# A change to a kernel

A Trainium2 kernel in raw Bass. Each change is traced through the code before it is run; then its result is given, and at the end why.

## The inputs

From the reference program:

~~~python
kernel_name = 'mk_seq_postln_d4_jaxref_r8_7db9e2'
~~~

The reference program's inputs, by name, type and shape:

~~~text
L0_attn_x: float32 [16, 256, 128]
L0_attn_wq_w: float32 [128, 128]
L0_attn_wq_b: float32 [128]
L0_attn_wk_w: float32 [128, 128]
L0_attn_wk_b: float32 [128]
L0_attn_wv_w: float32 [128, 128]
L0_attn_wv_b: float32 [128]
L0_attn_wo_w: float32 [128, 128]
L0_attn_wo_b: float32 [128]
L0_ffn_gate_w: float32 [128, 8]
L0_ffn_gate_b: float32 [8]
L0_ffn_w1: float32 [8, 128, 512]
L0_ffn_b1: float32 [8, 512]
L0_ffn_w2: float32 [8, 512, 128]
L0_ffn_b2: float32 [8, 128]
L1_attn_W_q: float32 [128, 128]
L1_attn_W_dkv: float32 [128, 32]
L1_attn_W_uk: float32 [32, 128]
L1_attn_W_uv: float32 [32, 128]
L1_attn_W_o: float32 [128, 128]
L1_attn_ln_gamma: float32 [32]
L1_attn_ln_beta: float32 [32]
L1_ffn_W_r: float32 [128, 128]
L1_ffn_W_k: float32 [128, 128]
L1_ffn_W_v: float32 [128, 128]
L1_ffn_mu_r: float32 [128]
L1_ffn_mu_k: float32 [128]
L2_attn_bv_q: float32 [16, 8]
L2_attn_bv_k: float32 [16, 8]
L2_attn_bv_v: float32 [16, 8]
L2_ffn_Wg: float32 [128, 8]
L2_ffn_W1: float32 [8, 128, 256]
L2_ffn_b1: float32 [8, 256]
L2_ffn_W2: float32 [8, 256, 128]
L2_ffn_b2: float32 [8, 128]
L3_attn_w_qkv: float32 [384, 128]
L3_attn_b_qkv: float32 [384]
L3_attn_w_o: float32 [128, 128]
L3_attn_b_o: float32 [128]
L3_ffn_W1: float32 [128, 512]
L3_ffn_b1: float32 [512]
L3_ffn_W2: float32 [512, 128]
L3_ffn_b2: float32 [128]
~~~

## The kernel

This version passes the check below. Parts that the changes do not touch are left out, as marked.

~~~python
from contextlib import ExitStack
import numpy as np
import concourse.bass as bass
from concourse import mybir
F32 = mybir.dt.float32
F32R = mybir.dt.float32r
BF16 = mybir.dt.bfloat16
ALU = mybir.AluOpType
ACT = mybir.ActivationFunctionType
AX = mybir.AxisListType
P = 128
B = 16
T = 2
# ... lines 14 to 25 left out
EARLY = 14
# ... lines 27 to 65 left out
        self.S = ctx.enter_context(nc.psum_tensor("S", [P, 2, 2, 512], F32))
# ... lines 67 to 347 left out
        def out_transposes(s, has_front, last=False):
# ... lines 349 to 366 left out
        def output(s, par, last=False):
# ... lines 368 to 736 left out
                    dve.wait_ge(e["add"].sem, e["add"].at(s - 1))
# ... lines 738 to 757 left out
                   .then_inc(e["add"].sem, 1)
                dve.wait_ge(e["add"].sem, e["add"].at(s))
# ... lines 760 to 833 left out
class SoftAttention:
    def __init__(self, c, name, kind, layer, w, select):
# ... lines 836 to 843 left out
        self.experts_after = self.experts_first = None
# ... lines 845 to 847 left out
        self.first, self.last = -3, B
# ... lines 849 to 852 left out
    def pool(self, pool):
# ... lines 854 to 859 left out
            pool.tensor_tensor(c.xres[:], c.X[:, s], w["bo2"][:].unsqueeze(1).broadcast_to((P, T, P)), ALU.add)\
                .then_inc(e["xres"].sem, 1)
        def causal(s, n):
            pool.wait_ge(e["probs"].sem, e["probs"].at(s, n + 1))
            if n % 3 < 2:
                block = c.probs[:, n].rearrange("p b (g t) q -> p (b g) t q", t=T)[:, :, 0, :]
                heads = G
            else:
                block, heads = c.probs[:, n].rearrange("p b g q -> p (b g) q"), 2 * G
            pool.affine_select(block, block, [[0, heads], [1, P]], ALU.is_ge, 0.0, base=0, channel_multiplier=-1)\
                .then_inc(e["sel"].sem, 1)
        def latent_rows(s):
            pool.wait_ge(e["lmv"].sem, e["lmv"].at(s))
            pool.tensor_tensor(w["lve"][:], w["lmv"][:, :, 1], c.eps[:], ALU.add).then_inc(e["lve"].sem, 1)
            pool.wait_ge(e["lve"].sem, e["lve"].at(s))
            pool.tensor_tensor(w["lrstd"][:], w["lve"][:], c.minus_half[:], ALU.pow).then_inc(e["lrstd"].sem, 1)
            pool.wait_ge(e["lrstd"].sem, e["lrstd"].at(s))
            if s > 0:
                pool.wait_ge(e["latt_ps"].sem, e["latt_ps"].at(s - 1))
            for t in range(T):
                pool.tensor_scalar(w["z"][:, t, 0:LAT], w["lat"][:, t, :], w["lmv"][:, t, 0:1], w["lrstd"][:, t:t + 1],
                                   ALU.subtract, ALU.mult).then_inc(e["z"].sem, 1)
        def norm(s):
            norm_rstd(c, e, pool, s)
            pool.wait_ge(e["rstd"].sem, e["rstd"].at(s))
            for t in range(T):
                pool.tensor_scalar(c.X[:, s, t, :], c.res[:, t, :], c.mv[:, t, 0:1], c.rstd[:, t:t + 1],
                                   ALU.subtract, ALU.mult).then_inc(e["x"].sem, 1)
        for k in range(self.first, self.last + 1):
            for j in range(6):
                if self.select and self.live(k):
                    causal(k, j)
                if j == 0 and self.experts_first and k < 0:
                    self.experts_first.pool_gathers(pool, k + 3)
                if j == 0 and self.live(k - 1):
                    residual_rows(k - 1)
# ... lines 896 to 903 stand in the diff
    def pe(self, pe):
        c, e, w, latent = self.c, self.e, self.w, self.kind == "latent"
        def fold():
            if latent:
                for n, weight in enumerate((w["uk"][:, 0, :], w["uk"][:, 1, :], w["uv"][:])):
                    mm = pe.matmul(c.O[:, 1, n:n + 1], weight, w["betac"][:], start=True, stop=True)
                mm.then_inc(self.fold_ps, 1)
                pe.wait_ge(self.fold, 5)
            else:
                pe.wait_ge(self.fold, 1)
            pe.matmul(c.O[:, 1, P:2 * P], w["column"][:], w["wo"][:], start=True, stop=True).then_inc(self.fold_ps, 1)
            pe.wait_ge(self.fold, self.folds)
        def x_transposes(s):
            if s == 2 and self.rest:
                pe.wait_ge(self.rest[0], self.rest[1])
            if latent:
                bank = c.O[:, 1]
                first = self.experts_first.e["x"]
                pe.wait_ge(first.sem, first.at(s))
                if s > 0:
                    pe.wait_ge(e["v"].sem, e["v"].at(s - 1))
            else:
                bank = c.A[:, 0]
                if s > 0:
                    pe.wait_ge(e["ks"].sem, e["ks"].at(s - 1))
            for t in range(T):
                mm = pe.transpose(bank[:, t * P:(t + 1) * P], c.X[:, s, t, :], c.ident[:])
            mm.then_inc(e["xt_ps"].sem, 1)
        def latent_rows(s):
            pe.wait_ge(e["xt"].sem, e["xt"].at(s))
            for t in range(T):
                mm = pe.matmul(c.O[:, 1, t * LAT:(t + 1) * LAT], c.xT[:, t * P:(t + 1) * P], w["dkv"][:], start=True, stop=True)
            mm.then_inc(e["lat_ps"].sem, 1)
        def latent_transposes(s):
            pe.wait_ge(e["z"].sem, e["z"].at(s))
            if s > 0:
# ... lines 940 to 1083 left out
            mm.then_inc(e["out_ps"].sem, 1)
        fold()
        for k in range(self.first, self.last + 1):
            for j in range(6):
                s, n = self.pass1_of(k, j)
                if self.live(s):
                    pass1(s, n)
                if self.live(k):
                    pass2(k, j)
                if j == 0:
                    if self.live(k + 2):
                        values(k + 2)
                    if self.live(k - 1):
                        weighted(k - 1, 1)
                elif j == 1:
                    if self.live(k - 1):
                        out_transposes(k - 1)
                    if latent and self.live(k + 3):
                        x_transposes(k + 3)
                        latent_rows(k + 3)
                elif j == 2:
                    if self.live(k - 1):
                        ctx_transposes(k - 1)
                    if self.live(k + 2):
                        stack(k + 2, 0)
                elif j == 3:
                    if self.live(k - 1):
                        output(k - 1)
                    if self.live(k + 2):
                        stack(k + 2, 1)
                elif j == 4:
                    if self.live(k):
                        weighted(k, 0)
                    if self.live(k + 3):
                        (latent_transposes if latent else x_transposes)(k + 3)
                else:
                    if self.live(k + 3):
# ... lines 1121 to 1128 stand in the diff
            act.wait_ge(e["xt_ps"].sem, e["xt_ps"].at(s))
            if s > 0:
                act.wait_ge(e["proj_ps"].sem, e["proj_ps"].at(s - 1))
                if not latent:
                    act.wait_ge(e["v_ps"].sem, e["v_ps"].at(s - 1))
            act.copy(c.xT[:], c.O[:, 1, 0:L] if latent else c.A[:, 0, 0:L]).then_inc(e["xt"].sem, 1)
        def latent_copy(s):
            act.wait_ge(e["lat_ps"].sem, e["lat_ps"].at(s))
            if s > 0:
                act.wait_ge(e["z"].sem, e["z"].at(s - 1))
            act.copy(w["lat"][:].rearrange("p t i -> p (t i)"), c.O[:, 1, 0:T * LAT]).then_inc(e["latc"].sem, 1)
        def latent_T_copy(s):
            act.wait_ge(e["latt_ps"].sem, e["latt_ps"].at(s))
            if s > 0:
                act.wait_ge(e["proj_ps"].sem, e["proj_ps"].at(s - 1))
                act.wait_ge(e["v_ps"].sem, e["v_ps"].at(s - 1))
            act.copy(w["latT"][:], c.A[:, 0, 0:L]).then_inc(e["latt"].sem, 1)
        def v_copy(s):
            act.wait_ge(e["v_ps"].sem, e["v_ps"].at(s))
            if s >= 3:
                act.wait_ge(e["pv"].sem, e["pv"].at(s - 3))
            act.copy(c.V[:, s % 3, :, :, 0:HD], c.O[:, 1, 0:L].rearrange("p (t h d) -> p t h d", t=T, d=HD))\
                .then_inc(e["v"].sem, 1)
        def round_hi(s):
            act.wait_ge(e["rot"].sem, e["rot"].at(s))
            if s > 0:
                act.wait_ge(e["kst_ps"].sem, e["kst_ps"].at(s - 1))
                act.wait_ge(e["lo"].sem, e["lo"].at(s - 1))
            act.copy(c.hi[:], c.rot[:]).then_inc(e["hi"].sem, 1)
        def q_copy(s):
            act.wait_ge(e["qst_ps"].sem, e["qst_ps"].at(s))
            if s >= 2:
                act.wait_ge(e["qm"].sem, e["qm"].at(s - 2))
            act.copy(c.QS[:, s % 2].rearrange("p g l -> p (g l)"), c.A[:].rearrange("p b n -> p (b n)")).then_inc(e["qs"].sem, 1)
        def k_copy(s):
            act.wait_ge(e["kst_ps"].sem, e["kst_ps"].at(s))
# ... lines 1165 to 1173 left out
                .then_inc(e["probs"].sem, 1)
        def o_copy(s, pr):
            act.wait_ge(e["pv"].sem, e["pv"].at(s, pr + 1))
            if s > 0:
                act.wait_ge(e["ctx_ps"].sem, e["ctx_ps"].at(s - 1))
            act.copy(c.OT[:, 2 * pr:2 * pr + 2].rearrange("p r l -> p (r l)"), c.O[:, 0]).then_inc(e["ot"].sem, 1)
        def ctx_copy(s):
            act.wait_ge(e["ctxt_ps"].sem, e["ctxt_ps"].at(s))
            if s > 0:
                act.wait_ge(e["out_ps"].sem, e["out_ps"].at(s - 1))
            act.copy(c.ctxT[:], c.O[:, 1, 0:L]).then_inc(e["ctxt"].sem, 1)
        for k in range(self.first, self.last + 1):
            for j in range(6):
                if j == 1 and self.live(k - 1):
                    o_copy(k - 1, 1)
                if self.live(k):
                    weights(k, j)
                if j == 0:
                    if self.live(k + 2):
                        v_copy(k + 2)
                elif j == 1:
                    if self.live(k + 2):
                        round_hi(k + 2)
                    if latent and self.live(k + 3):
                        x_copy(k + 3)
                        latent_copy(k + 3)
                elif j == 2:
                    if self.live(k - 1):
                        ctx_copy(k - 1)
                    if self.live(k + 2):
                        q_copy(k + 2)
                elif j == 3:
                    if self.live(k + 2):
                        k_copy(k + 2)
                elif j == 4:
                    if self.live(k):
# ... lines 1210 to 1221 stand in the diff
            if latent:
                dve.memset(w["z"][:], 0.0).then_inc(self.fold, 1)
                dve.tensor_scalar(w["ukf"][0:LAT].rearrange("p s d -> p (s d)"), w["uk"][:].rearrange("p s d -> p (s d)"),
                                  w["gammac"][:], None, ALU.mult).then_inc(self.fold, 1)
                dve.tensor_scalar(w["uvf"][0:LAT], w["uv"][:], w["gammac"][:], None, ALU.mult).then_inc(self.fold, 1)
                dve.wait_ge(self.fold_ps, 1)
                dve.tensor_copy(w["bqk"][:, :, 1], c.O[:, 1, 0:2]).then_inc(self.fold, 1)
                dve.tensor_scalar(w["column"][:], c.ones[:], c.O[:, 1, 2:3], None, ALU.mult).then_inc(self.fold, 1)
                dve.wait_ge(self.fold_ps, 2)
                dve.tensor_copy(w["bo2"][:], c.O[:, 1, P:2 * P]).then_inc(self.fold, 1)
            else:
                dve.tensor_scalar(w["column"][:], c.ones[:], w["bvc"][:], None, ALU.mult).then_inc(self.fold, 1)
                dve.wait_ge(self.fold_ps, 1)
                dve.tensor_tensor(w["bo2"][:], c.O[:, 1, P:2 * P], w["bo"][:], ALU.add).then_inc(self.fold, 1)
            dve.wait_ge(self.fold, self.folds)
        def latent_stats(s):
            dve.wait_ge(e["latc"].sem, e["latc"].at(s))
            for t in range(T):
                dve.bn_stats(w["lstats"][:, t, :], w["lat"][:, t, :]).then_inc(e["lbn"].sem, 1)
            if s > 0:
                dve.wait_ge(e["z"].sem, e["z"].at(s - 1))
            for t in range(T):
                dve.wait_ge(e["lbn"].sem, e["lbn"].at(s, t + 1))
                dve.bn_aggr(w["lmv"][:, t, :], w["lstats"][:, t, :]).then_inc(e["lmv"].sem, 1)
        def products(s, sw):
            if sw == 0 and s > 0:
                dve.wait_ge(e["rot"].sem, e["rot"].at(s - 1))
            dve.wait_ge(e["proj_ps"].sem, e["proj_ps"].at(s, sw + 1))
            for j in range(2):
                dve.scalar_tensor_tensor(c.t12[:, sw, j, :], c.A[:, sw, j * L:(j + 1) * L], w["bqk"][:, sw, j:j + 1],
                                         c.trig[:, self.layer, sw, :], ALU.add, ALU.mult).then_inc(e["t12"].sem, 1)
        def rotate(s):
            dve.wait_ge(e["t12"].sem, e["t12"].at(s))
            if s > 0:
                dve.wait_ge(e["lo"].sem, e["lo"].at(s - 1))
                dve.wait_ge(e["hi"].sem, e["hi"].at(s - 1))
# ... lines 1258 to 1301 left out
                out = c.ctx_sb[:, t, :].rearrange("p (g r d) -> p r g d", g=G, r=G)
                dve.tensor_tensor(out, sums, c.rinv[:, t].unsqueeze(3).broadcast_to((P, G, G, HD)), ALU.mult)\
                    .then_inc(e["ctx"].sem, 1)
        def residual(s):
            dve.wait_ge(e["out_ps"].sem, e["out_ps"].at(s))
            dve.wait_ge(e["xres"].sem, e["xres"].at(s))
            if s > 0:
                dve.wait_ge(e["x"].sem, e["x"].at(s - 1))
            dve.tensor_tensor(c.res[:], c.O[:, 1, 0:L].rearrange("p (t d) -> p t d", t=T), c.xres[:], ALU.add)\
                .then_inc(e["res"].sem, 1)
            norm_stats(c, e, dve, s)
        fold()
        for k in range(self.first, self.last + 1):
            for j in range(6):
                s, n = self.pass1_of(k, j)
                if self.live(s):
                    row_max(s, n)
                if j == 0:
                    if self.live(k + 2):
                        products(k + 2, 1)
                        rotate(k + 2)
                elif j == 1:
                    if self.live(k + 2):
                        round_lo(k + 2)
                    if self.live(k - 1):
                        context(k - 1)
                elif j == 2:
                    if latent and self.live(k + 3):
                        latent_stats(k + 3)
                elif j == 3:
                    if self.live(k - 1):
                        residual(k - 1)
                elif j == 4:
                    if self.live(k + 1):
                        max_columns(k + 1)
                else:
                    if self.live(k + 1):
# ... lines 1339 to 1346 stand in the diff
                    self.experts_first.dve_feed(dve, k + 4)
class ChannelMix:
    def __init__(self, c, name, w):
        self.c, self.w = c, w
        self.e = c.events(zero=1, xin=1, xt_ps=1, xt=1, mixed=2, xk=1, xr=1, k_ps=1, relu=1, act=1,
                          r_ps=1, v_ps=1, gate=1, gated=1, xres=1, **LN_EVENTS)
    def banks(self, par):
        c = self.c
        return [c.S[:, 0, 0], c.S[:, 0, 1], c.S[:, 1, 0], c.S[:, 1, 1]] if par else \
               [c.A[:, 0], c.A[:, 1], c.O[:, 0], c.O[:, 1]]
    def pool(self, pool):
        c, e = self.c, self.e
        def tail(s, par):
            if begun(s - 1):
                count = held(pool, e["res"].at(s - 1))
                pool.wait_ge(c.made, 1)
                pool.wait_ge(e["res"].sem, count)
            pool.tensor_copy(c.xres[:], c.X[:, s]).then_inc(e["xres"].sem, 1)
            norm_rstd(c, e, pool, s)
        def step(k, par, has_tail, has_front):
            if has_tail:
                tail(k - 1, 1 - par)
        pipeline(pool, lambda s, par: None, step, tail)
    def pe(self, pe):
        c, e, w = self.c, self.e, self.w
        def front(s, par):
            pe.wait_ge(e["xin"].sem, e["xin"].at(s))
            if begun(s - 2):
                pe.wait_ge(e["xt"].sem, e["xt"].at(s - 2))
            for t in range(T):
                mm = pe.transpose(self.banks(par)[0][:, t * P:(t + 1) * P], c.xin[:, par, t, :], c.ident[:])
            mm.then_inc(e["xt_ps"].sem, 1)
        def middle(s, par):
            xT, k, r, v = self.banks(par)
            pe.wait_ge(e["xk"].sem, e["xk"].at(s))
            if begun(s - 2):
                pe.wait_ge(e["relu"].sem, e["relu"].at(s - 2))
            pe.matmul(k[:, 0:L], w["wk"][:], w["xk"][:, par], start=True, stop=True).then_inc(e["k_ps"].sem, 1)
            pe.wait_ge(e["xr"].sem, e["xr"].at(s))
            if begun(s - 2):
                pe.wait_ge(e["gate"].sem, e["gate"].at(s - 2))
# ... lines 1388 to 1405 left out
    def act(self, act):
# ... lines 1407 to 1418 left out
        def middle(s, par):
# ... lines 1420 to 1430 left out
            act.activation(w["tanh"][:, par], self.banks(par)[2][:, 0:L], ACT.Tanh, scale=0.5).then_inc(e["gate"].sem, 1)
# ... lines 1432 to 1436 left out
    def dve(self, dve):
# ... lines 1438 to 1458 left out
        def tail(s, par):
            dve.wait_ge(e["v_ps"].sem, e["v_ps"].at(s))
            dve.wait_ge(e["gate"].sem, e["gate"].at(s))
# ... lines 1462 to 1740 left out
class Experts:
    def __init__(self, c, name, layer, w):
# ... lines 1743 to 1747 left out
        self.e = c.events(xin=1, xt_ps=1, xt=1, lg_ps=1, d=1, ex=1, gate=self.NG, sc=1, z=T, z_ps=1, zT=1,
# ... lines 1749 to 1798 left out
    def pe(self, pe):
        c, e, w, NJ = self.c, self.e, self.w, self.NJ
        def front(s, par, n):
# ... lines 1802 to 1809 left out
            elif n == 1:
# ... lines 1811 to 1814 left out
                for t in range(T):
                    mm = pe.matmul(c.A[:, 1, t * NE:(t + 1) * NE], xT[:, t * P:(t + 1) * P], w["gate"][:],
# ... lines 1817 to 1937 left out
    def dve(self, dve):
# ... lines 1939 to 1941 left out
        def gate(s, par, part):
            n = (0, 2, 5, 9, 13, 17)[part]
            def link(ins):
                nonlocal n
                n += 1
                ins.then_inc(e["gate"].sem, 1)
                count = held(dve, e["gate"].at(s, n))
                dve.wait_ge(c.made, 1)
                dve.wait_ge(e["gate"].sem, count)
# ... lines 1951 to 2055 left out
        def front(s, par):
            for part in range(6):
                gate(s, par, part)
            low(s, par)
            start_sum(s)
        def step(k, par, has_tail, has_front):
            for x in range(NE):
                if self.ND:
                    relu(k, x)
                if has_front and 2 <= x <= 6:
                    gate(k + 1, 1 - par, x - 2)
                if x > 0:
                    add(k, par, x - 1)
                if has_front and x == 6:
                    gate(k + 1, 1 - par, 5)
# ... lines 2071 to 2079 left out
class Routed:
# ... lines 2081 to 2083 left out
    def __init__(self, c, name, layer, w):
# ... lines 2085 to 2088 left out
        self.NT = (B * L + NE * (self.SLOTS - 1)) // self.SLOTS
        self.e = c.events(**{"res": 1, "bn": 2, "mv": 2, "ve": 2, "rstd": 1, "nmr": 1, "x": 2})
        names = ("xt_ps", "xt", "lg", "gate", "ex", "rank_ps", "za", "scat", "tx_ps", "hi", "lo", "whi", "wlo",
                 "w2c", "h_ps", "ha", "hd", "y_ps", "yg", "out0", "out1", "got0", "got1", "got2", "got3")
        self.s = {n: c.sem(f"{name}_{n}") for n in names + tuple(f"in{k}" for k in range(self.ROWS_AHEAD))}
        nc = c.nc
        self.rows = nc.dram_tensor(f"{name}_rows", [self.NT * self.SLOTS, P], F32, kind="Internal").ap()
        self.made = nc.dram_tensor(f"{name}_made", [self.NT * self.SLOTS, P], F32, kind="Internal").ap()
        self.LOGITS, self.CHOSEN, self.WEIGHT, self.SLOT = (3, 44), (24, 65), (26, 67), (41, 91)
        self.TILES = 98
        self.xT = [c.rot[:].rearrange("p j l -> p (j l)"), c.xin[:].rearrange("p a t d -> p (a t d)")]
        self.before = self.ready = self.cleared = None
    def columns(self, part):
        return (0, EARLY * T) if part == 0 else (EARLY * T, B * T)
    def z(self, n):
        return self.w["z"][n // (T * B // 2)][:, n // T % (B // 2), n % T, :]
    def scatter(self, pool, first, last):
        s, w = self.s, self.w
        for n in range(first, last):
            pool.wait_ge(s["za"], n + 1)
            pool.indirect_dma_start(self.rows, bass.IndirectOffsetOnAxis(w["sli"][:, n:n + 1], 0), self.z(n), None)\
                .then_inc(s["scat"], 16)
    def pool_early(self, pool, first, last):
        pool.wait_ge(self.cleared, 16)
        pool.wait_ge(self.s["gate"], self.SLOT[0])
        self.scatter(pool, first, last)
    def pool(self, pool):
        c, s, w, e = self.c, self.s, self.w, self.e
        n2 = self.NJ * P
        def fetch(j):
            par = j % 2
            x = pool.value_load(w["te"][0:1, j:j + 1], min_val=0, max_val=NE - 1)
            if j >= 2:
                pool.wait_ge(s["y_ps"], j - 1)
                pool.wait_ge(s["ha"], (j - 1) * self.NA)
                pool.wait_ge(s["hd"], (j - 1) * self.NA)
                pool.wait_ge(s["yg"], j - 1)
# ... lines 2126 to 2131 stand in the diff
        pool.wait_ge(s["gate"], self.TILES)
        for j in range(self.NT):
            fetch(j)
        pool.wait_ge(s["out0"], 16 * ((self.NT + 1) // 2))
        pool.wait_ge(s["out1"], 16 * (self.NT // 2))
        for q in range(4):
            self.gather(pool, q)
        self.scales(pool, 0)
        self.scales(pool, 1)
    def gather(self, pool, q):
        s, w, e = self.s, self.w, self.e
        if q >= 4:
            pool.wait_ge(e["res"].sem, e["res"].at(q - 4))
        for t in range(T):
            pool.indirect_dma_start(w["yt"][:, q % 4, t, :], None, self.made,
                                    bass.IndirectOffsetOnAxis(w["sli"][:, 2 * q + t:2 * q + t + 1], 0))\
                .then_inc(s[f"got{q % 4}"], 16)
    def scales(self, pool, g):
        w, e = self.w, self.e
        first, last = self.FED[g]
        at, count = slice(T * first, T * last), last - first
        n = T * count
        pool.wait_ge(e["mv"].sem, e["mv"].at(last - 1))
        pool.tensor_tensor(w["ves"][:, at], w["mvs"][:, at, 1], w["epss"][:, 0:n], ALU.add).then_inc(e["ve"].sem, count)
        pool.tensor_tensor(w["minus"][:, at], w["zeros"][:, 0:n], w["mvs"][:, at, 0], ALU.subtract).then_inc(e["ve"].sem, count)
        pool.wait_ge(e["ve"].sem, e["ve"].at(last - 1))
        pool.tensor_tensor(w["rstds"][:, at], w["ves"][:, at], w["halves"][:, 0:n], ALU.pow).then_inc(e["rstd"].sem, count)
        pool.wait_ge(e["rstd"].sem, e["rstd"].at(last - 1))
        pool.tensor_tensor(w["nmr"][:, at], w["minus"][:, at], w["rstds"][:, at], ALU.mult).then_inc(e["nmr"].sem, count)
    def pool_gathers(self, pool, step):
        for q in range(4 * step + 4, 4 * step + 8):
            self.gather(pool, q)
        self.scales(pool, step + 2)
    def pool_feed(self, pool, step):
        if step == 2:
            self.scales(pool, 5)
    def sync(self, sp):
        s, w = self.s, self.w
        def load(j):
            if j >= self.ROWS_AHEAD:
                sp.wait_ge(s["tx_ps"], j - self.ROWS_AHEAD + 1)
            sp.dma_start(w["rows"][:, j % self.ROWS_AHEAD].rearrange("p (t d) -> p t d", t=T),
                         self.rows[j * self.SLOTS:(j + 1) * self.SLOTS].rearrange("(t p) d -> p t d", t=T))\
              .then_inc(s[f"in{j % self.ROWS_AHEAD}"], 16)
        def store(j):
            sp.wait_ge(s["yg"], j + 1)
            sp.dma_start(self.made[j * self.SLOTS:(j + 1) * self.SLOTS].rearrange("(t p) d -> p t d", t=T), w["yg"][j % 2])\
              .then_inc(s[f"out{j % 2}"], 16)
        sp.wait_ge(s["scat"], 16 * B * T)
        for j in range(self.ROWS_AHEAD):
            load(j)
        for j in range(self.NT):
            store(j)
            if j + self.ROWS_AHEAD < self.NT:
                load(j + self.ROWS_AHEAD)
    def pair_transposes(self, pe, p):
        c, s = self.c, self.s
        if p < EARLY // 2:
            x, rmax = self.before.e["x"], self.before.e["rmax"]
            pe.wait_ge(x.sem, x.at(2 * p + 1))
            pe.wait_ge(rmax.sem, rmax.at(B - 1))
            bank = c.S[:, 0, 0]
            if p > 0:
                pe.wait_ge(s["xt"], p)
        else:
            bank = c.S[:, 1, 0]
        for n in range(2 * T):
            mm = pe.transpose(bank[:, n * P:(n + 1) * P], c.X[:, 2 * p + n // T, n % T, :], c.ident[:])
        mm.then_inc(s["xt_ps"], 1)
    def pair_logits(self, pe, p):
        c, s, w = self.c, self.s, self.w
        pe.wait_ge(s["xt"], p + 1)
        for i in range(2 * T):
            n = 2 * T * p + i
            mm = pe.matmul(c.S[:, 0, 1, n * NE:(n + 1) * NE], self.xT[p % 2][:, i * P:(i + 1) * P], w["gate"][:],
                           start=True, stop=True)
        mm.then_inc(s["lg"], 1)
    def ranks(self, pe, part):
        c, s, w = self.c, self.s, self.w
        first, last = self.columns(part)
        bank, chosen = c.S[:, part, part], w["ohb"][:, first * NE:last * NE]
        width = (last - first) * NE
        pe.wait_ge(s["gate"], self.CHOSEN[part])
        pe.matmul(bank[:, 0:width], w["earlier"][:], chosen, start=True, stop=True)
        pe.matmul(bank[:, L:L + width], w["ones_b"][:], chosen, start=True, stop=True).then_inc(s["rank_ps"], 1)
    def pe_early(self, pe, j):
        if j == 0:
            pe.wait_ge(self.ready[0], self.ready[1])
        first, last = ((0, 1), (1, 3), (3, 5), (5, 7))[j] if j < 4 else (0, 0)
        for p in range(first, last):
            self.pair_transposes(pe, p)
            if p > 0:
                self.pair_logits(pe, p - 1)
        if j == 4:
            self.pair_logits(pe, EARLY // 2 - 1)
        if j == 7:
# ... lines 2228 to 2235 stand in the diff
            if j >= 2:
                pe.wait_ge(s["hi"], j - 1)
                pe.wait_ge(s["lo"], j - 1)
            for t in range(T):
                mm = pe.transpose(c.A[:, j % 2, t * P:(t + 1) * P], w["rows"][:, j % self.ROWS_AHEAD, t * P:(t + 1) * P],
                                  c.ident[:])
            mm.then_inc(s["tx_ps"], 1)
        def hidden(j):
            par = j % 2
            pe.wait_ge(s["lo"], j + 1)
            pe.wait_ge(s["wlo"], j + 1)
            if j >= 2:
                pe.wait_ge(s["ha"], (j - 1) * NA)
                pe.wait_ge(s["hd"], (j - 1) * NA)
            for n in range(NJ):
                half, col = n // NA, (n % NA) * L
                out, chunk = c.S[:, par, half, col:col + L], slice(n * P, (n + 1) * P)
                pe.matmul(out, w["whi"][par][:, chunk], c.hi[:, par], start=True, stop=False)
                pe.matmul(out, w["whi"][par][:, chunk], c.lo[:, par], start=False, stop=False)
                mm = pe.matmul(out, w["wlo"][par][:, chunk], c.hi[:, par], start=False, stop=True)
                if n % NA == NA - 1:
                    mm.then_inc(s["h_ps"], 1)
        def output(j):
            par = j % 2
            pe.wait_ge(s["ha"], (j + 1) * NA)
            pe.wait_ge(s["hd"], (j + 1) * NA)
            pe.wait_ge(s["w2c"], 3 * j + 3)
            if j >= 2:
                pe.wait_ge(s["yg"], j - 1)
            for t in range(T):
                for n in range(NJ):
                    mm = pe.matmul(c.O[:, par, t * P:(t + 1) * P], w["h"][:, par, n, t * P:(t + 1) * P],
                                   w["w2c"][:, par, n * P:(n + 1) * P], start=n == 0, stop=n == NJ - 1)
            mm.then_inc(s["y_ps"], 1)
        tile_transposes(0)
        for j in range(self.NT):
            hidden(j)
            if j + 1 < self.NT:
                tile_transposes(j + 1)
            if j > 0:
                output(j - 1)
        output(self.NT - 1)
    def act_exponentials(self, act, part):
        first, last = self.columns(part)
        act.wait_ge(self.s["gate"], self.LOGITS[part])
        act.activation(self.w["EX"][:, first:last], self.w["LG"][:, first:last], ACT.Exp).then_inc(self.s["ex"], 1)
    def weighted_rows(self, act, first, last):
        c, s, w = self.c, self.s, self.w
        for n in range(first, last):
            act.activation(self.z(n), c.X[:, n // T, n % T, :], ACT.Copy, scale=w["wt"][:, n:n + 1]).then_inc(s["za"], 1)
    def act_early(self, act, j):
        if j == 1:
            act.wait_ge(self.s["gate"], self.WEIGHT[0])
            self.weighted_rows(act, 0, 12)
        elif j == 5:
# ... lines 2291 to 2296 stand in the diff
        def weights_hi(j):
            x = act.value_load(w["te"][0:1, j:j + 1], min_val=0, max_val=NE - 1)
            if j >= 2:
                act.wait_ge(s["h_ps"], 2 * (j - 1))
                act.wait_ge(s["wlo"], j - 1)
            act.copy(w["whi"][j % 2], w["w1"][:, x, :]).then_inc(s["whi"], 1)
        def rows_hi(j):
            act.wait_ge(s["tx_ps"], j + 1)
            if j >= 2:
                act.wait_ge(s["h_ps"], 2 * (j - 1))
                act.wait_ge(s["lo"], j - 1)
            act.copy(c.hi[:, j % 2], c.A[:, j % 2, 0:L]).then_inc(s["hi"], 1)
        def relu(j):
            par = j % 2
            act.wait_ge(s["h_ps"], 2 * j + 1)
            act.wait_ge(s["w2c"], 3 * j + 1)
            if j >= 2:
                act.wait_ge(s["y_ps"], j - 1)
            for n in range(NA):
                act.activation(w["h"][:, par, n], c.S[:, par, 0, n * L:(n + 1) * L], ACT.Relu, bias=w["b1c"][:, par, n:n + 1])\
                   .then_inc(s["ha"], 1)
        act.wait_ge(s["gate"], self.TILES)
        weights_hi(0)
        rows_hi(0)
        for j in range(self.NT):
            if j + 1 < self.NT:
                weights_hi(j + 1)
                rows_hi(j + 1)
            relu(j)
        self.rows_write(act, 0)
        self.rows_write(act, 1)
    def rows_write(self, act, q):
        c, w, e = self.c, self.w, self.e
        act.wait_ge(e["nmr"].sem, e["nmr"].at(q))
        for t in range(T):
            n = 2 * q + t
# ... lines 2333 to 2335 left out
        first, last = self.FED[step + 1]
        for q in range(first, last):
            self.rows_write(act, q)
    def link(self, dve, ins):
        self.linked += 1
        ins.then_inc(self.s["gate"], 1)
        dve.wait_ge(self.s["gate"], self.linked)
    def pair_copy(self, dve, p):
# ... lines 2344 to 2347 left out
        dve.tensor_copy(self.xT[p % 2], c.S[:, 0, 0] if p < EARLY // 2 else c.S[:, 1, 0]).then_inc(s["xt"], 1)
    def choose(self, dve, part):
        c, s, w = self.c, self.s, self.w
        first, last = self.columns(part)
        N = last - first
        def link(ins):
            self.link(dve, ins)
        def by_token(col):
            return col.unsqueeze(2).broadcast_to((P, N, NE))
        def by_expert(r):
            return r.unsqueeze(1).broadcast_to((P, N, NE))
        LG, EX, PR, T1, OH1, OH2, C = (w[k][:, first:last, :] for k in ("LG", "EX", "PR", "T1", "OH1", "OH2", "C"))
        mx, total, inv, v1, m1, v2, m2, top = (w["tok"][:, k, first:last] for k in range(8))
        dve.wait_ge(s["lg"], last // (2 * T))
        link(dve.tensor_tensor(LG, c.S[:, 0, 1, first * NE:last * NE].rearrange("p (j x) -> p j x", x=NE),
                               by_expert(w["bg"][:]), ALU.add))
        link(dve.tensor_reduce(mx, LG, AX.X, ALU.max, negate=True))
        link(dve.tensor_tensor(LG, LG, by_token(mx), ALU.add))
        assert self.linked == self.LOGITS[part]
        dve.wait_ge(s["ex"], part + 1)
        link(dve.tensor_reduce(total, EX, AX.X, ALU.add))
        link(dve.reciprocal(inv, total))
        link(dve.tensor_tensor(PR, EX, by_token(inv), ALU.mult))
        link(dve.tensor_reduce(v1, PR, AX.X, ALU.max))
        link(dve.tensor_tensor(T1, PR, by_token(v1), ALU.is_equal))
        link(dve.tensor_tensor(T1, T1, by_expert(w["down"][:]), ALU.mult))
        link(dve.tensor_reduce(m1, T1, AX.X, ALU.max))
        link(dve.tensor_tensor(OH1, by_expert(w["down"][:]), by_token(m1), ALU.is_equal))
        link(dve.scalar_tensor_tensor(C, OH1, -2.0, PR, ALU.mult, ALU.add))
        link(dve.tensor_reduce(v2, C, AX.X, ALU.max))
        link(dve.tensor_tensor(T1, C, by_token(v2), ALU.is_equal))
        link(dve.tensor_tensor(T1, T1, by_expert(w["down"][:]), ALU.mult))
        link(dve.tensor_reduce(m2, T1, AX.X, ALU.max))
        link(dve.tensor_tensor(OH2, by_expert(w["down"][:]), by_token(m2), ALU.is_equal))
        link(dve.tensor_tensor(T1, OH1, OH2, ALU.add))
        link(dve.tensor_tensor(C, T1, PR, ALU.mult))
        link(dve.scalar_tensor_tensor(T1, C, 0.0, by_expert(w["up"][:]), ALU.is_gt, ALU.mult))
        link(dve.tensor_reduce(top, T1, AX.X, ALU.max))
        link(dve.tensor_tensor(OH1, by_expert(w["up"][:]), by_token(top), ALU.is_equal))
        link(dve.tensor_tensor(T1, C, OH1, ALU.mult))
        link(dve.tensor_copy(w["ohb"][:, first * NE:last * NE].rearrange("p (j x) -> p j x", x=NE), OH1))
        assert self.linked == self.CHOSEN[part]
        link(dve.tensor_reduce(w["wt"][:, first:last], T1, AX.X, ALU.add))
        link(dve.memset(mx, 0.0))
        assert self.linked == self.WEIGHT[part]
    def slots(self, dve, part):
        c, s, w = self.c, self.s, self.w
        first, last = self.columns(part)
# ... lines 2396 to 2408 left out
        bank, width = c.S[:, part, part], N * NE
# ... lines 2410 to 2437 left out
            link(dve.tensor_tensor(upto, upto, totals, ALU.subtract))
            link(dve.scalar_tensor_tensor(shift, starts, float(self.SLOTS), shift, ALU.mult, ALU.add))
            link(dve.tensor_tensor(upto_x, upto_x, shift.unsqueeze(2).broadcast_to((P, NE, N)), ALU.add))
            link(dve.tensor_tensor(T1, bank[:, 0:width].rearrange("p (j x) -> p j x", x=NE),
                                   upto.rearrange("p (x j) -> p j x", x=NE), ALU.add))
            link(dve.tensor_scalar(cap, ends, float(self.SLOTS), None, ALU.mult))
            link(dve.tensor_tensor(OH2, T1, by_expert(cap), ALU.is_ge))
            link(dve.scalar_tensor_tensor(C, OH2, float(self.SLOTS), by_expert(jump), ALU.mult, ALU.mult))
            link(dve.tensor_tensor(T1, T1, C, ALU.add))
        link(dve.tensor_tensor(T1, T1, OH1, ALU.mult))
        link(dve.tensor_reduce(mx, T1, AX.X, ALU.add))
        link(dve.tensor_copy(w["sli"][:, first:last], mx))
        assert self.linked == self.SLOT[part]
    def tile_experts(self, dve):
        w, NT = self.w, self.NT
        ends, ends2 = w["per"][:, 2], w["per"][:, 7]
        tiles = w["tiles"][:, 0:NT].unsqueeze(2).broadcast_to((P, NT, NE))
        past, tef, tef2 = w["past"][:, 0:NT], w["tef"][:, 0:NT], w["tef2"][:, 0:NT]
        self.link(dve, dve.tensor_tensor(past, tiles, ends.unsqueeze(1).broadcast_to((P, NT, NE)), ALU.is_ge))
        self.link(dve, dve.tensor_reduce(tef, past, AX.X, ALU.add))
        self.link(dve, dve.scalar_tensor_tensor(tef, past[:, :, NE - 1], -float(NE), tef, ALU.mult, ALU.add))
        self.link(dve, dve.tensor_tensor(past, tiles, ends2.unsqueeze(1).broadcast_to((P, NT, NE)), ALU.is_ge))
        self.link(dve, dve.tensor_reduce(tef2, past, AX.X, ALU.add))
        self.link(dve, dve.tensor_tensor(tef, tef, tef2, ALU.add))
        self.link(dve, dve.tensor_scalar(w["te"][:, 0:NT], tef, float(NE - 1), None, ALU.min))
        assert self.linked == self.TILES
    def dve_early(self, dve, j):
        if j == 0:
            dve.wait_ge(self.ready[0], self.ready[1])
            self.linked = 0
        first, last = ((0, 1), (1, 3), (3, 5), (5, 7))[j] if j < 4 else (0, 0)
        for p in range(first, last):
            self.pair_copy(dve, p)
        if j == 4:
            self.choose(dve, 0)
        if j == 6:
# ... lines 2474 to 2480 stand in the diff
        def weights_lo(j):
            x = dve.value_load(w["te"][0:1, j:j + 1], min_val=0, max_val=NE - 1)
            dve.wait_ge(s["whi"], j + 1)
            if j >= 2:
                dve.wait_ge(s["h_ps"], 2 * (j - 1))
            dve.tensor_tensor(w["wlo"][j % 2], w["w1"][:, x, :], w["whi"][j % 2].bitcast(F32), ALU.subtract).then_inc(s["wlo"], 1)
        def rows_lo(j):
            dve.wait_ge(s["hi"], j + 1)
            if j >= 2:
                dve.wait_ge(s["h_ps"], 2 * (j - 1))
            dve.tensor_tensor(c.lo[:, j % 2], c.A[:, j % 2, 0:L], c.hi[:, j % 2].bitcast(F32), ALU.subtract).then_inc(s["lo"], 1)
        def relu(j):
            par = j % 2
            dve.wait_ge(s["h_ps"], 2 * j + 2)
            dve.wait_ge(s["w2c"], 3 * j + 1)
            if j >= 2:
                dve.wait_ge(s["y_ps"], j - 1)
            for k in range(NA):
                dve.tensor_scalar(w["h"][:, par, NA + k], c.S[:, par, 1, k * L:(k + 1) * L], w["b1c"][:, par, NA + k:NA + k + 1],
                                  0.0, ALU.add, ALU.max).then_inc(s["hd"], 1)
        def finish(j):
            dve.wait_ge(s["y_ps"], j + 1)
            dve.wait_ge(s["w2c"], 3 * j + 3)
            if j >= 2:
                dve.wait_ge(s[f"out{j % 2}"], 16 * (j // 2))
            dve.tensor_tensor(w["yg"][j % 2], c.O[:, j % 2, 0:L].rearrange("p (t d) -> p t d", t=T),
                              w["b2c"][:, j % 2].unsqueeze(1).broadcast_to((P, T, P)), ALU.add).then_inc(s["yg"], 1)
        weights_lo(0)
        rows_lo(0)
        for j in range(self.NT):
            if j + 1 < self.NT:
                weights_lo(j + 1)
                rows_lo(j + 1)
            relu(j)
            if j > 0:
                finish(j - 1)
# ... lines 2517 to 2532 left out
def build(nc, x, out, d):
    with ExitStack() as ctx:
# ... lines 2535 to 2590 left out
        for layer, hidden in ((0, d["w1_0"].shape[2]), (2, d["w1_2"].shape[2])):
            nj = hidden // P
            moe[layer] = m = dict(
                hidden=hidden, w1=sb(f"ew1_{layer}", [P, NE, hidden]), w2=sb(f"ew2_{layer}", [P, NE * nj, P]),
                b1=sb(f"eb1_{layer}", [P, NE * nj]), b2=sb(f"eb2_{layer}", [NE, P]), gate=sb(f"eg_{layer}", [P, NE]),
# ... lines 2596 to 2600 left out
            load(f"moe{layer}", m["gate"][:], d[f"gate_{layer}"])
# ... lines 2602 to 2617 left out
        routed = dict(
            hidden=m0["hidden"], w1=m0["w1"], gate=m0["gate"], bg=m0["bg"],
# ... lines 2620 to 2659 left out
        phases[0][1].experts_after = phases[2][1].experts_first = phases[1][1]
# ... lines 2661 to 2731 left out
            dve.tensor_scalar(routed["earlier"][:], c.mask_f[:, 0], 0.0, None, ALU.is_lt).then_inc(made, 1)
# ... lines 2733 to 2753 left out
def shape_constants():
# ... lines 2755 to 2758 left out
    slots = {0: (0, 1), 1: (2,), 2: (0, 2), 3: (1,)}
    spread = np.zeros((P, 4, G, P), f)
    for kind, ss in slots.items():
# ... lines 2762 to 2781 left out
def layout(inputs):
# ... lines 2783 to 2800 left out
    for layer, pre, names in ((0, "L0_ffn_", ("gate_w", "w1", "b1", "w2", "b2")), (2, "L2_ffn_", ("Wg", "W1", "b1", "W2", "b2"))):
        gate, w1, b1, w2, b2 = (a[pre + n] for n in names)
        out[f"gate_{layer}"], out[f"b2_{layer}"] = gate, b2
# ... lines 2804 to 2827 left out
~~~

## The check

Each version is built for the chip and then run in the instruction-level simulator with its race detector on. The run must end, and the outputs must be finite and agree with the reference within bounds. A version can fail by a data race, a semaphore race, a deadlock, NaN or inf, wrong values, a read of memory that it has not written, or a refusal by the build. The simulator fills memory that was never written with NaN and refuses most reads of bytes that still belong to an earlier tile.

## Change 1, to the kernel above

~~~diff
--- before.py
+++ after.py
@@ -896,8 +896,6 @@
                 if j == 3 and self.kind == "latent" and self.live(k + 3):
                     latent_rows(k + 3)
                 if j == 4 and self.live(k - 1):
-                    if self.experts_after and k == self.last:
-                        self.experts_after.pool_early(pool, 0, 6)
                     norm(k - 1)
             if self.experts_first and k < 0:
                 self.experts_first.pool_feed(pool, k + 3)
@@ -1121,8 +1119,6 @@
                         projections(k + 3)
                     if self.live(k + 1):
                         maxima(k + 1)
-                if self.experts_after and k >= B - 1:
-                    self.experts_after.pe_early(pe, j if k == B - 1 else 6 + j)
     def act(self, act):
         c, e, w, latent = self.c, self.e, self.w, self.kind == "latent"
         def x_copy(s):
@@ -1210,12 +1206,8 @@
                         o_copy(k, 0)
                     if self.live(k + 3):
                         (latent_T_copy if latent else x_copy)(k + 3)
-                if self.experts_after and (k, j) == (B - 1, 5):
-                    self.experts_after.act_exponentials(act, 0)
                 if self.experts_first and j == 5 and -3 <= k <= 0:
                     self.experts_first.act_feed(act, k + 4)
-                if self.experts_after and k == B:
-                    self.experts_after.act_early(act, j)
     def dve(self, dve):
         c, e, w, latent = self.c, self.e, self.w, self.kind == "latent"
         def fold():
@@ -1339,8 +1331,6 @@
                         add_max(k + 1)
                     if self.live(k + 3):
                         products(k + 3, 0)
-                if self.experts_after and k >= B - 1:
-                    self.experts_after.dve_early(dve, j if k == B - 1 else 6 + j)
                 if self.experts_first and (k, j) == (self.first, 0):
                     self.experts_first.dve_feed(dve, 0)
                 if self.experts_first and j == 3 and k < 0:
@@ -2126,6 +2116,7 @@
             pool.tensor_copy(w["b1c"][:, par, 0:self.NJ], w["b1x"][:, x, :]).then_inc(s["w2c"], 1)
             pool.tensor_copy(w["w2c"][:, par, 0:n2], w["w2x"][:, x, :]).then_inc(s["w2c"], 1)
             pool.tensor_copy(w["b2c"][:, par], w["b2x"][:, x, :]).then_inc(s["w2c"], 1)
+        self.pool_early(pool, 0, 6)
         self.scatter(pool, 6, EARLY * T)
         pool.wait_ge(s["gate"], self.SLOT[1])
         self.scatter(pool, EARLY * T, B * T)
@@ -2228,8 +2219,11 @@
             self.ranks(pe, 0)
     def pe(self, pe):
         c, s, w, NJ, NA = self.c, self.s, self.w, self.NJ, self.NA
+        for j in range(5):
+            self.pe_early(pe, j)
         self.pair_transposes(pe, EARLY // 2)
         self.pair_logits(pe, EARLY // 2)
+        self.ranks(pe, 0)
         self.ranks(pe, 1)
         def tile_transposes(j):
             pe.wait_ge(s[f"in{j % self.ROWS_AHEAD}"], 16 * (j // self.ROWS_AHEAD + 1))
@@ -2291,6 +2285,9 @@
             self.weighted_rows(act, 12, EARLY * T)
     def act(self, act):
         c, s, w, e, NJ, NA = self.c, self.s, self.w, self.e, self.NJ, self.NA
+        self.act_exponentials(act, 0)
+        act.wait_ge(s["gate"], self.WEIGHT[0])
+        self.weighted_rows(act, 0, EARLY * T)
         self.act_exponentials(act, 1)
         act.wait_ge(s["gate"], self.WEIGHT[1])
         self.weighted_rows(act, EARLY * T, B * T)
@@ -2474,7 +2471,11 @@
             self.slots(dve, 0)
     def dve(self, dve):
         c, s, w, e, NJ, NA = self.c, self.s, self.w, self.e, self.NJ, self.NA
+        for j in range(4):
+            self.dve_early(dve, j)
         self.pair_copy(dve, EARLY // 2)
+        self.choose(dve, 0)
+        self.slots(dve, 0)
         self.choose(dve, 1)
         self.slots(dve, 1)
         self.tile_experts(dve)
~~~

### Trace

1. The diff in order.
- Attention `pool`: `pool_early(pool, 0, 6)` goes (waits on `cleared`, `gate`, `za`; scatters to `rows`).
- Attention `pe`: `pe_early` goes (banks S[0,0] and S[0,1]; `xt_ps`, `lg`, `rank_ps`).
- Attention `act`: `act_exponentials(act, 0)` and `act_early` go (EX, z; `ex`, `za`).
- Attention `dve`: `dve_early` goes (xT, the choice tables, `sli`; `xt`, `gate`).
- Routed `pool`: `pool_early(pool, 0, 6)` now precedes `scatter(pool, 6, 28)`.
- Routed `pe`: `pe_early` for j = 0..4, then pair 7's transposes and logits, then `ranks(0)`, then `ranks(1)`.
- Routed `act`: exponentials 0, a wait for `WEIGHT[0]`, rows 0..27, then part 1.
- Routed `dve`: `dve_early` for j = 0..3, `pair_copy(7)`, `choose(0)`, `slots(0)`, then part 1.

2. Constants. EARLY is 14, so pairs 0..6 are early, pair 7 is X[:,14] and X[:,15], and `columns(0)` is 0..28. Each pair has 4 token columns. Pair 7's logits go to S[:,0,1] from column 28*NE, beside part 0's columns 0..28*NE in one 2 KiB bank.

3. Are all early pieces still issued once? On PE, j = 0..3 covers pairs 0; 1,2; 3,4; 5,6, with logits 0..5 trailing, and j = 4 adds logits 6. `ranks(0)`, formerly reached at j == 7, is now called directly. On DVE, j = 0..3 gives copies 0..6, and choose and slots, formerly at j == 4 and j == 6, are called directly. ACT rows 0..11 and 12..27 become one range, 0..27. Nothing is missing or doubled.

4. Do DVE's link counts still hold? `self.linked = 0` runs in `dve_early(dve, 0)`. `choose(0)` ends at 26 and `slots(0)` at 41. `choose(1)` makes three links to 44, as `LOGITS[1]` asserts, then reaches 65 and 67. `slots(1)` ends at 91 and the tile experts at 98. `pair_copy` increments `xt`, not `gate`, so placing copy 7 before `choose(0)` shifts no count.

5. Is there a cycle of waits? First trip: PE transposes pair 0, DVE copies it (`xt` = 1), PE transposes pair 1 after `xt` >= 1, then logits 0. Middle trip: transposes 4 wait for `xt` >= 4, then logits 3 for `xt` >= 4, both given by copy 3. Last: logits 6 wait for `xt` >= 7, transposes 7 have no such wait, and logits 7 wait for `xt` >= 8, which copy 7 gives. `choose(0)` waits for `lg` >= 28 // 4 = 7 and for `ex` >= 1; ACT gives the latter at `gate` 3. PE's `ranks(0)` waits for 24, which DVE reaches without anything that PE issues from `ranks(0)` on. ACT's rows wait for 26, Pool's for 41. No cycle appears in the printed waits; the waits inside `pair_copy` are left out.

6. Bank S[0,0]: `ranks(0)` overwrites it after copies 0..6 read it. PE has already waited for `xt` >= 8, so those reads are complete. Bank S[1,0]: transposes 7 write it and copy 7 reads it; the branch has no wait, but it stands after the attention phase on PE, as previously. The lines joining the phases are left out.

7. Bank S[0,1]: what kept logits 7 away from `choose(0)`'s read? In the earlier order PE ran `ranks(0)` at k = B, j = 1, with `pe.wait_ge(s["gate"], self.CHOSEN[part])`, i.e. `gate` >= 24. The read `link(dve.tensor_tensor(LG, c.S[:, 0, 1, first * NE:last * NE]...` is link 1. `pair_logits(pe, EARLY // 2)` came after that wait, hence after the read.

8. In the new order `self.pair_logits(pe, EARLY // 2)` precedes `self.ranks(pe, 0)`. Its only wait is `pe.wait_ge(s["xt"], p + 1)`, that is `xt` >= 8, which `pair_copy(7)` provides. That copy stands just before `choose(0)` on DVE. The read in `choose(0)` waits only for `lg` >= 7, given by logits 6, which PE issued before transposes 7 and which complete before them, since the Trainium skill's TensorE page says matmuls complete in program order. So `lg` is already 7 when copy 7 ends.

9. One event therefore releases both sides: PE's four matmuls into S[:,0,1] at 28*NE..32*NE, and DVE's read of S[:,0,1] at 0..28*NE. PE's `gate` wait comes later, and DVE waits for `lg` >= 8 only in `choose(1)`. Nothing orders the two. Do disjoint columns excuse it? No: the Trainium skill's PSUM page counts a TensorE write and a VectorE read of one bank and quadrant as a collision even with disjoint columns, with no arbitration. Both use all 128 partitions, so every quadrant is shared.

10. Could the overlap be missed in time? DVE proceeds straight from copy 7 to the read, and PE waits for that same copy, so the accesses meet almost at once. The `start=True` flags clear only written-bits, so the values of finished logits would survive.

11. The remaining places. z is written by ACT before each scatter through `pool.wait_ge(s["za"], n + 1)`. `sli` columns 0..27 stand behind `gate` 41. `ranks(1)` uses S[1,1], away from `slots(0)`'s S[0,0]. EX and LG parts are separate columns. `choose(1)` reads S[0,1] after `lg` >= 8, and PE writes that bank no more until the `hidden` loop. That loop follows `scat`, `sli` and `gate` 91 through the row loads. These places close.

12. Weighing. Counts, waits and operands hold. The lost order between logits 7 and `choose(0)`'s read in bank S[0,1] is met early and on essentially every schedule. The expected failure is a PSUM bank conflict between PE and DVE; a pass would need a detector that compares only bytes.

Verdict before the run: it fails with a data race (chance of passing: 17 in 100).

### Result

The version failed with a data race.

~~~text
PsumBankConflict: PSUM bank conflict (core 0): PE WRITE(S) and the earlier DVE READ(S) both use PSUM bank 3, partitions 0-31, and nothing orders them: the earlier instruction is DVE instruction #424 and engine PE is only synchronized with DVE instructions through #423.
Prior Instruction I-19720 : DVE TensorTensor wait:S[moe0_lg]>=7 out=[dt.float32@t12_set:[[1024, 128], [1, 224]]] in=[dt.float32@S_set+512:[[2048, 128], [1, 224]], dt.float32@ebg_0_set:[[8, 128], [0, 28], [1, 8]]] op=AluOpType.add  update:S[moe0_gate]++1
Current Instruction I-6050 :  PE Matmult wait:S[moe0_xt]>=8 out=[dt.float32@S_set+736:[[2048, 128], [1, 8]]] in=[dt.float32@eg_0_set:[[8, 128], [1, 8]], dt.float32@xin_set:[[512, 128], [1, 128]]] start_tensor_calc=True stop_tensor_calc=True tile_size=(128, 128) tile_position=(0, 0) 
~~~

## Trying a fix

Steps 7 to 9 found this fault. DVE's LG add, waiting `moe0_lg`>=7, reads `S_set+512` for 224 columns; PE's pair 7 logits, waiting `moe0_xt`>=8, write `S_set+736`, in PSUM bank 3. The repair must put `ranks(pe, 0)` and its wait for `gate` >= 24 before those logits.

~~~diff
--- before.py
+++ after.py
@@ -2223,6 +2223,6 @@
             self.pe_early(pe, j)
         self.pair_transposes(pe, EARLY // 2)
+        self.ranks(pe, 0)
         self.pair_logits(pe, EARLY // 2)
-        self.ranks(pe, 0)
         self.ranks(pe, 1)
         def tile_transposes(j):
~~~

A `gate` count of 24 places logits 7 after the LG add at link 1. No cycle arises: transposes 7 still precede `ranks(pe, 0)`, and `choose(0)` needs only `lg` 7 and `ex` 1. `S[:, 0, 0]` is free because copies 0 to 6 precede the links on DVE. Counts stay as they were. The remaining risk is a later fault, hidden so far, in the moved Pool or ACT work or in left-out waits. Chance of passing: 88 in 100.

The patched version passed the check.

The run confirms that order on the `gate` semaphore removes the conflict and that no hidden fault follows in the simulator; the patched version was not run on a chip. The patch cures the fault. "The repair must put `ranks(pe, 0)`" first is too strong: `gate` >= 1, the LG add's own increment, would do by the printed code, waited for inside `pair_logits` for pair 7. Waiting for 24 also puts logits 7 after links 2 to 24.

## Why change 1 failed

The rule is that a TensorE write and a VectorE read in one PSUM bank and one quadrant of 32 partitions need an order, whichever columns they use; it comes from the message and the Trainium skill's PSUM page. Before the change, `ranks(0)` at k = B, j = 1 supplied it through its `CHOSEN[0]` wait. On a chip the result could be harmed: that page measured PSUM_COLLISION with wrong read data, though a given run must overlap in time (not run).

The trace in hindsight. Steps 7 to 9 decided it, and they hold. The message settles step 12's doubt: between two engines in PSUM, the checker compares bank and quadrant, not bytes. Steps 5 and 6 rested partly on left-out lines, the waits inside `pair_copy` and the joining of the phases; the patched version, with the same calls and two of them swapped, bears them out in the simulator. Step 10's timing on a chip is not run.

To carry over. When calls are reordered on the PE queue, list the waits each moved call carried and which later PSUM writes leaned on them; compare those writes with other engines' reads and writes by bank and quadrant, not by column.
